# Four-layer transformer forward pass with split-precision attention over eight batches

A Trainium2 kernel in raw Bass, and a series of changes to it. Each change is traced through the code, then its result is given.

The kernel runs a list of stages, and each stage contributes its own instructions to the PE, ACT, DVE, Pool and SP queues. `NormT` normalises eight batches where `norm` is given, transposes them on PE through two alternating banks, `g.pT` and `g.pC`, and lets ACT copy them into `g.hT`; with `split` set, ACT's `high` and Pool's `low` also write a high and a low part into `g.split`. `Project`, `CrossAttention` and `Mlp` then multiply these tokens by weights in two halves of four batches, the first half gated by `half_prev` and the second by `prev`. `CrossAttention` walks eight head pairs, with projections in `g.pS`, transposes and values in `g.pT` and `g.pC`, and output sums kept in `g.acc`. Semaphores order everything; `counts` shares them between stages of one kind, and `Count` adds a base to each waited value.

## The inputs

The reference program's inputs, by name, type and shape:

~~~text
x: float32 [8, 128, 256]
ctx_2048: float32 [8, 128, 256]
mask_Bx1xSxS2_ff0: float32 [8, 1, 128, 128]
mask_1x1xSxS2_fc1: float32 [1, 1, 128, 128]
mask_Bx1xSxS2_ff1: float32 [8, 1, 128, 128]
L0_xattn_Wqkv0: float32 [3072, 128]
L0_xattn_Wqkv1: float32 [3072, 128]
L0_xattn_Winj0: float32 [3072, 128]
L0_xattn_Winj1: float32 [3072, 128]
L0_xattn_Wo: float32 [128, 1024]
L0_xattn_bo: float32 [128]
L0_xattn_r_w_bias: float32 [16, 64]
L1_xattn_Wq: float32 [256, 256]
L1_xattn_bq: float32 [256]
L1_xattn_Wk: float32 [256, 64]
L1_xattn_bk: float32 [64]
L1_xattn_Wv: float32 [256, 64]
L1_xattn_bv: float32 [64]
L1_xattn_Wo: float32 [256, 256]
L1_xattn_bo: float32 [256]
L1_xattn_gamma: float32 [256]
L1_xattn_beta: float32 [256]
L2_xattn_ln1_scale: float32 [256]
L2_xattn_ln1_offset: float32 [256]
L2_xattn_wq1: float32 [256, 2048]
L2_xattn_bq1: float32 [2048]
L2_xattn_wk1: float32 [256, 2048]
L2_xattn_bk1: float32 [2048]
L2_xattn_wv1: float32 [256, 2048]
L2_xattn_bv1: float32 [2048]
L2_xattn_wo1: float32 [2048, 256]
L2_xattn_bo1: float32 [256]
L2_xattn_bias_k1: float32 [1, 1, 16, 128]
L2_xattn_bias_v1: float32 [1, 1, 16, 128]
L2_xattn_ln2_scale: float32 [256]
L2_xattn_ln2_offset: float32 [256]
L2_xattn_wq2: float32 [256, 2048]
L2_xattn_bq2: float32 [2048]
L2_xattn_wk2: float32 [256, 2048]
L2_xattn_bk2: float32 [2048]
L2_xattn_wv2: float32 [256, 2048]
L2_xattn_bv2: float32 [2048]
L2_xattn_wo2: float32 [2048, 256]
L2_xattn_bo2: float32 [256]
L2_xattn_bias_k2: float32 [1, 1, 16, 128]
L2_xattn_bias_v2: float32 [1, 1, 16, 128]
L2_xattn_ln_mlp_scale: float32 [256]
L2_xattn_ln_mlp_offset: float32 [256]
L2_xattn_w_fc1: float32 [256, 1024]
L2_xattn_b_fc1: float32 [1024]
L2_xattn_w_fc2: float32 [1024, 256]
L2_xattn_b_fc2: float32 [256]
L3_xattn_ln1_s: float32 [256]
L3_xattn_ln1_b: float32 [256]
L3_xattn_w_qkv: float32 [256, 768]
L3_xattn_b_qkv: float32 [768]
L3_xattn_w_ao: float32 [256, 256]
L3_xattn_b_ao: float32 [256]
L3_xattn_ln2_s: float32 [256]
L3_xattn_ln2_b: float32 [256]
L3_xattn_w_q: float32 [256, 256]
L3_xattn_b_q: float32 [256]
L3_xattn_w_kv: float32 [256, 512]
L3_xattn_b_kv: float32 [512]
L3_xattn_w_co: float32 [256, 256]
L3_xattn_b_co: float32 [256]
L3_xattn_ln3_s: float32 [256]
L3_xattn_ln3_b: float32 [256]
L3_xattn_w1: float32 [256, 1024]
L3_xattn_b1: float32 [1024]
L3_xattn_w2: float32 [1024, 256]
L3_xattn_b2: float32 [256]
~~~

## The kernel

This version passes the check below. Parts that the changes do not touch are left out, as marked.

~~~python
from contextlib import ExitStack
import numpy as np
import concourse.bass as bass
from concourse import mybir
F32 = mybir.dt.float32
F32R = mybir.dt.float32r
ALU = mybir.AluOpType
ACT = mybir.ActivationFunctionType
AX = mybir.AxisListType
P = 128
B = 8
D = 256
KC = D // P
T = B * P
NPAIR = 8
HALF = T // 2
ROWS = ["l1_bv", "l1_bo", "l1_gamma", "l1_beta", "l2_bo1", "l2_bo2", "l2_b_fc2",
        "l3_bv", "l3_b_ao", "l3_bv2", "l3_b_co", "l3_b2"]
COLS = {}
NCOLS = 0
for _name, _n in [("l0_bo", 1), ("l1_bq", 2), ("l1_bk", 2),
                  ("l2_ln1_scale", 2), ("l2_ln1_offset", 2), ("l2_ln2_scale", 2), ("l2_ln2_offset", 2),
# ... lines 23 to 28 left out
class Shared:
    def __init__(self, nc, ctx, ins):
        self.nc, self.ctx, self.ins = nc, ctx, ins
        self.shared = {}
        def sb(name, shape, dtype=F32):
            return ctx.enter_context(nc.sbuf_tensor(name, shape, dtype))
        def alias(parts, size, name, shape):
            with ExitStack() as inner:
                out = [inner.enter_context(nc.sbuf_tensor(n, dims, F32)) for n, dims in parts]
# ... lines 38 to 73 left out
        self.acc = [ctx.enter_context(nc.psum_tensor(f"acc{i}", [P, 512], F32)) for i in range(4)]
        self.pS = [ctx.enter_context(nc.psum_tensor(f"pS{i}", [P, 512], F32)) for i in range(2)]
        self.pT = ctx.enter_context(nc.psum_tensor("pT", [P, 512], F32))
        self.pC = ctx.enter_context(nc.psum_tensor("pC", [P, 512], F32))
    def row(self, name):
        return self.rows[:, ROWS.index(name), :]
    def col(self, name):
        at, n = COLS[name]
        return self.cols[:, at:at + n]
    def counts(self, kind, **totals):
        out = []
        for name, total in totals.items():
            if (kind, name) not in self.shared:
                self.shared[kind, name] = [self.sem(f"{kind}_{name}"), 0]
            entry = self.shared[kind, name]
# ... lines 89 to 91 left out
    def sem(self, name):
        return self.ctx.enter_context(self.nc.semaphore(name))
class Count:
    def __init__(self, sem, base):
        self.sem, self.base = sem, base
def wait(e, count, value):
    if isinstance(count, Count):
        e.wait_ge(count.sem, count.base + value)
    else:
        e.wait_ge(count, value)
class Ring:
    def __init__(self, kinds, depth):
        self.kinds, self.depth = kinds, depth
    def before(self, n, i):
        m = n - self.depth
        if m < 0:
            if isinstance(i, int) and i == 0:
                return None
            m, i = m + len(self.kinds), i - 1
        kind = self.kinds[m]
        return kind, i * self.kinds.count(kind) + self.kinds[:m + 1].count(kind)
PAIRS = [(0, 0), (0, 1), (1, 0)]
PARTS = [(c, *pair) for c in range(KC) for pair in PAIRS]
class Layer0:
    SCALE = 64 ** -0.5
    QK = [(q, half, chunk) for q in range(2) for half in range(2) for chunk in range(2)]
    PACK = 12 * P + 1
    def __init__(self, g):
# ... lines 120 to 133 left out
        self.w_lo = s("l0_weights_low_ready")
        self.qk_hi = s("l0_q_k_high_ready")
        self.qk_lo = s("l0_q_k_low_ready")
        self.v_full = s("l0_values_in_bank")
        self.v_ready = s("l0_values_ready")
        self.t_full = s("l0_t_bank_full")
        self.pt0 = s("l0_probsT_half0_ready")
        self.pt1 = s("l0_probsT_half1_ready")
        self.c_full = s("l0_c_bank_full")
        self.ctx = s("l0_ctx_ready")
        self.acc_done = s("l0_acc_units_done")
        self.nmax = s("l0_negmax_ready")
        self.rec = s("l0_recip_ready")
        self.norm0 = s("l0_probs_half0_normalised")
        self.norm1 = s("l0_probs_half1_normalised")
        self.f_x = s("l0_sum_ready")
        self.f_mean = s("l0_mean_ready")
        self.f_xc = s("l0_centered_ready")
        self.f_sq = s("l0_square_ready")
        self.f_var = s("l0_var_ready")
        self.f_sd = s("l0_std_ready")
        self.f_rs = s("l0_rstd_ready")
        self.x_done = s("l0_output_ready")
        self.z = g.x[:, :, :]
        self.u = g.hT[:, :, :].rearrange("p c t -> p (c t)").rearrange("p (b l) -> p b l", b=B)
        flat = [[g.split[:, m, k, :, :].rearrange("p c t -> p (c t)") for k in range(2)] for m in range(2)]
        self.zu = [[a.rearrange("p (b l) -> p b l", b=B) for a in parts] for parts in flat]
        self.kz = [a[:, :].rearrange("p (b h l) -> p b h l", b=B, h=2) for a in (g.kz_hi, g.kz_lo)]
# ... lines 162 to 194 left out
    def at(array, p):
        return array[bass.ds(p, 1)].rearrange("a p n -> (a p) n")
    def pe(self, e):
# ... lines 198 to 200 left out
        def claim(n, p):
            need = ring.before(n, p)
            if need is not None:
                e.wait_ge({"dve": self.qk_lo, "act": self.s_free}[need[0]], need[1])
        def project_qk(p, groups=range(8)):
            if groups[0] == 0:
                e.wait_ge(self.w_lo, 4 * (p + 1))
            for n in groups:
                q, half, chunk = self.QK[n]
                claim(n, p)
                if isinstance(p, int) and p == 0 and n < 3:
                    e.wait_ge(self.src_lo, 4 if n < 2 else 8)
                bs, ls = slice(4 * half, 4 * half + 4), slice(chunk * P, chunk * P + P)
# ... lines 214 to 217 left out
        def project_v(b, p):
            if b >= 2:
                e.wait_ge(self.v_ready, 8 * p + b - 1)
            elif not (isinstance(p, int) and p == 0):
                e.wait_ge((self.pt1, self.ctx)[b], 8 * p)
            for j in range(2):
# ... lines 224 to 250 left out
        def context(u, h, p):
# ... lines 252 to 261 left out
            if h == 1:
                mm.then_inc(self.c_full, 1)
        def output(u, p, first):
            e.wait_ge(self.ctx, 8 * p + u + 1)
            if u == 0:
                e.wait_ge(self.wo_loaded, 16 * (p + 1))
            e.matmul(g.acc[u // 2][:, (u % 2) * D:(u % 2) * D + D], self.wo, g.cx[:, u % 2, :],
                     start=first and u % 2 == 0, stop=True, skip_group_check=True)\
                .then_inc(self.acc_done, 1)
        def steps(slots, p, first):
            for s in slots:
                for it in range(2):
# ... lines 274 to 290 left out
        steps(range(B), 0, True)
        def pair(p, first):
            for t in range(4):
                steps([B + t], p - 1, first)
# ... lines 295 to 311 left out
    def var_bank(self, c):
        g = self.g
        return (g.pS[0], g.pS[1], g.pT, g.pC)[c]
    def xs(self, c):
        return self.g.x[:, 2 * c:2 * c + 2, :].rearrange("p b l -> p (b l)")
# ... lines 317 to 327 left out
        def high_weights(k):
            ws = slice(4 * P * k, 4 * P * (k + 1))
            e.activation(g.wS[:, 0, ws], g.wA[:, ws], ACT.Copy).then_inc(self.w_hi, 1)
# ... lines 331 to 395 left out
    def std(self, e, c):
        e.wait_ge(self.f_var, c + 1)
        e.activation(self.g.E[:, c, 0:512], self.var_bank(c)[:, :], ACT.Sqrt, bias=self.eps)\
            .then_inc(self.f_sd, 1)
    def dve(self, e):
# ... lines 401 to 426 left out
        def evacuate_v(b, p):
            e.wait_ge(self.v_full, 8 * p + b + 1)
            e.tensor_copy(g.v[:, b, :], (g.pT, g.pC)[b % 2][:, 0:D]).then_inc(self.v_ready, 1)
# ... lines 430 to 447 left out
        def low_qk(p, groups=range(8)):
            for n in groups:
                q, half, chunk = self.QK[n]
                high = 12 * p + (n if q == 0 else 4 + 2 * (n - 4))
                e.wait_ge(self.qk_hi, high + 1)
                src = bank[n % 2][:, :].rearrange("p (b l) -> p b l", b=4)
                bs, ls = slice(4 * half, 4 * half + 4), slice(chunk * P, chunk * P + P)
# ... lines 455 to 458 left out
                else:
                    for h in range(2):
                        rows = slice(64 * h, 64 * h + 64)
                        if h == 1:
                            e.wait_ge(self.qk_hi, high + 2)
                        i = e.scalar_tensor_tensor(out=self.kz[1][rows, bs, h, ls], in0=src[rows],
                                                   scalar=self.SCALE,
# ... lines 466 to 509 left out
    def pool(self, e):
# ... lines 511 to 515 left out
        def zeros(a, h):
            return a[64 - 64 * h:128 - 64 * h, :, h, :].bitcast(F32)
# ... lines 518 to 531 left out
        def pair(p, more):
            for u in range(B):
                e.wait_ge(self.rec, 16 * p + 2 * u + 1)
                e.tensor_tensor(self.E[:, u % 4, 0, :, :], self.E[:, u % 4, 0, :, :],
                                self.st[:, 3, u % 4, 0, :].unsqueeze(2).broadcast_to([P, 2, D]),
                                ALU.mult).then_inc(self.norm0, 1)
                if more and u >= 4:
                    e.wait_ge(self.w_hi, 2 * p + 3 + (u - 4) // 2)
                    low_weights(u - 4)
# ... lines 541 to 544 left out
GROUPS = B // 2
# ... lines 546 to 559 left out
class NormT:
    def __init__(self, g, name, dst, x_ready, prev, norm=None, split=False):
        self.g, self.dst, self.x_ready, self.prev, self.norm = g, dst, x_ready, prev, norm
        self.split = split
        if split:
            (self.hi, self.lo) = g.counts("norm_t_split", high_ready=B, low_ready=B)
        (self.stats, self.aggr, self.veps, self.rstd, self.h, self.t_full, self.done) = g.counts(
# ... lines 567 to 574 left out
    def sp(self, e):
        pass
    def dve(self, e):
        if not self.norm:
            return
        for k in range(GROUPS + 1):
# ... lines 581 to 590 left out
    def pool(self, e):
        if not self.norm:
            return
        for k in range(GROUPS):
            row_rstd(self, e, k)
            if self.split and k >= 2:
                self.low(e, k - 2)
        if self.split:
            self.low(e, GROUPS - 2)
            self.low(e, GROUPS - 1)
    def low(self, e, k):
        for b in (2 * k, 2 * k + 1):
            wait(e, self.hi, b + 1)
            hi, lo = (self.g.split[:, 1, part, :, b * P:b * P + P] for part in range(2))
            e.tensor_tensor(lo, self.dst[:, :, b * P:b * P + P], hi.bitcast(F32), ALU.subtract)\
                .then_inc(self.lo.sem, 1)
    def pe(self, e):
        g = self.g
        for sem, value in self.prev:
            wait(e, sem, value)
        for b in range(B):
            if self.norm:
                wait(e, self.h, b + 1)
            else:
                wait(e, self.x_ready[0], self.x_ready[1](b))
            if b >= 2:
                wait(e, self.done, b - 1)
            for c in range(KC):
                src = g.hn[:, b % 4, c * P:c * P + P] if self.norm else g.x[:, b, c * P:c * P + P]
                mm = e.transpose(self.banks[b % 2][:, c * P:c * P + P], src, g.ident)
            mm.then_inc(self.t_full.sem, 1)
    def act(self, e):
        g = self.g
        for b in range(B):
            wait(e, self.t_full, b + 1)
            bank = self.banks[b % 2]
            if self.norm:
                scale, offset = self.norm
                for c in range(KC):
                    i = e.activation(self.dst[:, c, b * P:b * P + P], bank[:, c * P:c * P + P],
                                     ACT.Identity, scale=scale[:, c:c + 1], bias=offset[:, c:c + 1])
            else:
                i = e.activation(self.dst[:, :, b * P:b * P + P],
                                 bank[:, 0:D].rearrange("p (c t) -> p c t", c=KC), ACT.Copy)
            i.then_inc(self.done.sem, 1)
            if self.split and b >= 1:
                self.high(e, b - 1)
        if self.split:
            self.high(e, B - 1)
    def high(self, e, b):
        wait(e, self.done, b + 1)
        ts = slice(b * P, b * P + P)
        e.activation(self.g.split[:, 1, 0, :, ts], self.dst[:, :, ts], ACT.Copy).then_inc(self.hi.sem, 1)
    def read_x(self):
        return (self.h, B) if self.norm else (self.t_full, B)
    def drained(self, batches=B):
        return [(self.done, batches)] + ([(self.lo, batches)] if self.split else [])
class SplitContext:
    def __init__(self, g, free):
        self.g, self.free = g, free
        self.hi, self.lo = g.sem("context_high_ready"), g.sem("context_low_ready")
    def sp(self, e):
        pass
    pe = pool = sp
    def act(self, e):
        g = self.g
        for sem, value in self.free:
            wait(e, sem, value)
        for c in range(KC):
            for half in range(2):
                ts = slice(half * HALF, half * HALF + HALF)
                e.activation(g.split[:, 0, 0, c, ts], g.cT[:, c, ts], ACT.Copy).then_inc(self.hi, 1)
    def dve(self, e):
        g = self.g
        for c in range(KC):
            for half in range(2):
                ts = slice(half * HALF, half * HALF + HALF)
                e.wait_ge(self.hi, 2 * c + half + 1)
                e.tensor_tensor(g.split[:, 0, 1, c, ts], g.cT[:, c, ts],
                                g.split[:, 0, 0, c, ts].bitcast(F32), ALU.subtract).then_inc(self.lo, 1)
    def drained(self):
        return [(self.lo, 4)]
class Project:
    def __init__(self, g, name, prev, w_loaded, q_src, kv_src, wq, wk, wv, bq, bk, bv, groups,
                 keys_ahead=False):
        self.g, self.prev, self.w_loaded, self.keys_ahead = g, prev, w_loaded, keys_ahead
        self.srcs, self.ws, self.bs = (kv_src, q_src), (wk, wq), (bk, bq)
        self.kv_src, self.wv, self.bv, self.groups = kv_src, wv, bv, groups
        (self.full, self.qk, self.vs, self.ones) = g.counts(
            "project", projection_in_bank=16, q_k_ready=8, v_ready=B, v_ones_set=2)
        self.qT = g.qT[:, :].rearrange("p (m t) -> p m t", m=2)
        self.kT = g.kT[:, 0:2 * T].rearrange("p (m t) -> p m t", m=2)
        self.vx = g.big[:, 4096:8192].rearrange("p (b g n) -> p b g n", b=B, g=4)
        self.banks = g.acc
    def sp(self, e):
        pass
    def project(self, e, which):
        n = 4 * which
        for half in range(2):
            if half == 1 and not (self.keys_ahead and which == 0):
                for sem, value in self.prev:
                    wait(e, sem, value)
            for m in range(2):
                if n >= 4:
                    wait(e, self.qk, n - 3)
                for c in range(KC):
                    mm = e.matmul(self.banks[n % 4][:, :], self.ws[which][:, c, m * P:m * P + P],
                                  self.srcs[which][:, c, half * HALF:half * HALF + HALF],
                                  start=c == 0, stop=c == KC - 1)
                mm.then_inc(self.full.sem, 1)
                n += 1
    def pe(self, e):
        for sem, value in self.half_prev + self.w_loaded:
            wait(e, sem, value)
        if not self.keys_ahead:
            self.project(e, 0)
        self.project(e, 1)
        width = self.wv.shape[2]
        for b in range(B):
            if b < 4:
                wait(e, self.qk, 5 + b)
            else:
                wait(e, self.vs, b - 3)
            for c in range(KC):
                mm = e.matmul(self.banks[b % 4][:, 0:width], self.kv_src[:, c, b * P:b * P + P],
                              self.wv[:, c, :], start=c == 0, stop=c == KC - 1)
            mm.then_inc(self.full.sem, 1)
    def evacuate(self, e, which):
        n, dst = 4 * which, (self.kT, self.qT)[which]
        for half in range(2):
            for m in range(2):
                wait(e, self.full, n + 1)
                e.activation(dst[:, m, half * HALF:half * HALF + HALF], self.banks[n % 4][:, :],
                             ACT.Identity, bias=self.bs[which][:, m:m + 1]).then_inc(self.qk.sem, 1)
                n += 1
    def act(self, e):
        if not self.keys_ahead:
            self.evacuate(e, 0)
        self.evacuate(e, 1)
# ... lines 730 to 738 left out
    def pool(self, e):
        for sem, value in self.prev:
            wait(e, sem, value)
        e.memset(self.vx[:, :, 0:self.groups, 64:65], 1.0).then_inc(self.ones.sem, 1)
        wait(e, self.ones, 1)
        e.memset(self.vx[:, :, 0:self.groups, 65:128], 0.0).then_inc(self.ones.sem, 1)
    def drained(self):
        return [(self.qk, 8), (self.vs, B), (self.ones, 2)]
class SmallHeads:
    def __init__(self, g, name, project, hd, scale, multiply, masks_ready):
# ... lines 749 to 757 left out
        self.N = B * self.G
        (self.keys, self.s_full, self.scaled, self.masked, self.min, self.exp,
         self.t_full, self.pt, self.c_full, self.rec, self.done) = g.counts(
            "small_heads", keys_masked=self.N, scores_in_bank=self.N,
# ... lines 762 to 778 left out
    def sp(self, e):
        pass
    def unit(self, n):
        b, gr = divmod(n, self.G)
        return b, gr, gr // self.per_tile, 4 * (gr % self.per_tile)
# ... lines 784 to 804 left out
    def mul_mask(self, b):
        b = 0 if self.one_mask else b
        return self.g.mask[:, b, :].unsqueeze(1).broadcast_to([P, 4, P])
    def amask(self, b):
        b = 0 if self.one_mask else b
        return self.g.amask[:, b, :].unsqueeze(1).broadcast_to([P, 4, P])
    def pe(self, e):
        g = self.g
        for sem, value in self.q_ready:
            wait(e, sem, value)
        for s in range(self.N + 4):
            if s < self.N:
                n = s
                b, _, m, _ = self.unit(n)
                wait(e, self.keys, n + 1)
                if n >= 2:
                    wait(e, self.scaled, n - 1)
                e.matmul(self.bS[n % 2][:, :], self.qT[:, m, b * P:b * P + P], self.km[:, n % 3],
                         start=True, stop=True).then_inc(self.s_full.sem, 1)
            n = s - 3
            if 0 <= n < self.N:
                wait(e, self.exp, n + 1)
                if n >= 2:
                    wait(e, self.pt, n - 1)
                for j in range(4):
                    mm = e.transpose(self.bT[n % 2][:, j * P:j * P + P], self.E[:, n % 4, j, :],
                                     g.ident)
                mm.then_inc(self.t_full.sem, 1)
            n = s - 4
            if 0 <= n < self.N:
                b, gr, _, _ = self.unit(n)
                if n == 0:
                    for sem, value in self.v_ready:
                        wait(e, sem, value)
                wait(e, self.pt, n + 1)
                if n >= 2:
                    wait(e, self.done, n - 1)
                for j in range(4):
                    mm = e.matmul(self.bC[n % 2][:, j * P:j * P + P], self.PT[:, n % 2, j, :],
                                  self.vx[:, b, 0 if self.hd == 8 else gr, :], start=True, stop=True)
                mm.then_inc(self.c_full.sem, 1)
    def act(self, e):
        for s in range(self.N + 2):
            n = s - 2
            if n >= 0:
                wait(e, self.t_full, n + 1)
                e.activation(self.PT[:, n % 2], self.bT[n % 2][:, :]
                             .rearrange("p (j t) -> p j t", j=4), ACT.Copy).then_inc(self.pt.sem, 1)
            n = s
            if n < self.N:
                wait(e, self.min, n + 1)
                if n >= 4:
                    wait(e, self.t_full, n - 3)
                for j in range(4):
                    i = e.activation(self.E[:, n % 4, j, :], self.sm[:, n % 4, j, :], ACT.Exp,
                                     bias=self.mn[:, n % 4, j:j + 1], scale=-1.0)
                i.then_inc(self.exp.sem, 1)
    def dve(self, e):
        g, hd = self.g, self.hd
        for sem, value in self.masks_ready:
            wait(e, sem, value)
        for s in range(self.N + 5):
            n = s
            if n < self.N:
                b = self.unit(n)[0]
                wait(e, self.s_full, n + 1)
                if n >= 4:
                    wait(e, self.exp, n - 3)
                e.scalar_tensor_tensor(out=self.sm[:, n % 4],
                                       in0=self.bS[n % 2][:, :].rearrange("p (j t) -> p j t", j=4),
# ... lines 875 to 897 left out
    def drained(self):
        return [(self.done, self.N), (self.pt, self.N)]
class OutProject:
    def __init__(self, g, name, prev, heads, wo, bo, x_read, w_loaded):
        self.g, self.prev, self.heads, self.wo, self.bo = g, prev, heads, wo, bo
        self.x_read, self.w_loaded = x_read, w_loaded
# ... lines 904 to 908 left out
    def sp(self, e):
        pass
    def pool(self, e):
        pass
# ... lines 913 to 917 left out
    def pe(self, e):
        g = self.g
        for sem, value in self.prev + self.w_loaded:
            wait(e, sem, value)
        for s in range(B + 1):
            if s < B:
                b = s
                if b >= 2:
                    wait(e, self.cx, b - 1)
                for c in range(KC):
                    mm = e.transpose(self.bT[b % 2][:, c * P:c * P + P], g.v[:, b, c * P:c * P + P],
                                     g.ident)
                mm.then_inc(self.t_full.sem, 1)
            b = s - 1
            if b >= 0:
                wait(e, self.cx, b + 1)
                if b >= 2:
                    wait(e, self.x, b - 1)
                for c in range(KC):
                    mm = e.matmul(self.bO[b % 2][:, 0:D], g.cx[:, b % 2, c * P:c * P + P],
                                  self.wo[:, c, :], start=c == 0, stop=c == KC - 1)
                mm.then_inc(self.o_full.sem, 1)
    def act(self, e):
        g = self.g
        for b in range(B):
            wait(e, self.t_full, b + 1)
            if b >= 2:
                wait(e, self.o_full, b - 1)
            e.activation(g.cx[:, b % 2, :], self.bT[b % 2][:, 0:D], ACT.Copy).then_inc(self.cx.sem, 1)
# ... lines 947 to 953 left out
    def drained(self):
        return [(self.x, B), (self.cx, B)]
# ... lines 956 to 965 left out
    def sp(self, e):
        pass
# ... lines 968 to 985 left out
    def pool(self, e):
        for k in range(GROUPS):
            row_rstd(self, e, k)
class Mlp:
    def __init__(self, g, name, prev, func, b1, b2, x_read, ins_names, w_free):
        self.g, self.prev, self.func, self.b1, self.b2, self.x_read = g, prev, func, b1, b2, x_read
        self.ins_names, self.w_free = ins_names, w_free
        (self.w_loaded, self.xb, self.f_full, self.gelu, self.o_full, self.x) = g.counts(
# ... lines 994 to 997 left out
    def sp(self, e):
        pass
    def load(self, e):
        g = self.g
        for sem, value in self.w_free:
            wait(e, sem, value)
        e.dma_start(g.w1[:, :, :], g.ins[self.ins_names[0]]).then_inc(self.w_loaded.sem, 16)
        e.dma_start(g.w2[:, :, :], g.ins[self.ins_names[1]]).then_inc(self.w_loaded.sem, 16)
    def pool(self, e):
        wait(e, *self.x_read)
        for b in range(B):
            e.tensor_tensor(self.g.x[:, b, :], self.g.x[:, b, :], self.b2, ALU.add)\
                .then_inc(self.xb.sem, 1)
    def pe(self, e):
        g = self.g
        wait(e, self.w_loaded, 32)
        n = 0
        for half in range(2):
            for sem, value in (self.half_prev, self.prev)[half]:
                wait(e, sem, value)
            for f in range(8):
                if n >= 4:
                    wait(e, self.gelu, n - 3)
                for c in range(KC):
                    mm = e.matmul(g.acc[n % 4][:, :], g.w1[:, c, f * P:f * P + P],
                                  g.hT[:, c, half * HALF:half * HALF + HALF],
                                  start=c == 0, stop=c == KC - 1)
                mm.then_inc(self.f_full.sem, 1)
                n += 1
        for b in range(B):
            wait(e, self.gelu, 8 if b < 4 else 16)
            if b >= 4:
                wait(e, self.x, b - 3)
            for f in range(8):
                mm = e.matmul(self.bO[b % 4][:, 0:D], self.gT[:, f, b * P:b * P + P], g.w2[:, f, :],
                              start=f == 0, stop=f == 7)
            mm.then_inc(self.o_full.sem, 1)
    def act(self, e):
        n = 0
        for half in range(2):
            for f in range(8):
                wait(e, self.f_full, n + 1)
                e.activation(self.gT[:, f, half * HALF:half * HALF + HALF], self.g.acc[n % 4][:, :],
                             self.func, bias=self.b1[:, f:f + 1]).then_inc(self.gelu.sem, 1)
                n += 1
# ... lines 1043 to 1049 left out
    def drained(self):
        return [(self.x, B), (self.gelu, 16)]
class CrossAttention:
    SCALE = 128 ** -0.5
    PACK = 3 * KC * D + 6
    def __init__(self, g, name, layer, prev, x_read, bo, w_free, wo_free):
        self.g, self.layer, self.prev, self.x_read, self.bo = g, layer, prev, x_read, bo
        self.w_free, self.wo_free = w_free, wo_free
        (self.w_loaded, self.bv_loaded, self.wo_loaded, self.bvx, self.bk, self.xb,
# ... lines 1059 to 1088 left out
    def sources(self):
        return (self.g.ins[f"{k}{self.layer}"] for k in ("l2_w_", "l2_bv_", "l2_wo_"))
# ... lines 1091 to 1096 left out
            wait(e, sem, value)
        self.load_wo(e, wo[0:1].rearrange("a p n -> (a p) n"))
    def load_w(self, e, w, rows):
        g = self.g
        e.dma_start(g.wA[:, 0:self.PACK], w).then_inc(self.w_loaded.sem, 16)
        e.dma_start(g.bv[:, :, :].rearrange("p k n -> p (k n)"), rows.broadcast_to([P, 2 * D]))\
            .then_inc(self.bv_loaded.sem, 16)
    def project(self, e, which, p=0):
        g = self.g
        if which == 0:
            wait(e, self.w_lo, 2 * p + 1)
        n = 4 * which
        for half in range(2):
            if which == 1 and isinstance(p, int) and p == 0:
                for sem, value in (self.half_prev, self.prev)[half]:
                    wait(e, sem, value)
            for h in range(2):
                self.claim(e, n, p)
                for i, (c, kw, ks) in enumerate(PARTS):
                    mm = e.matmul(g.pS[n % 2][:, :], self.w[:, kw, 1 - which, c, h * P:h * P + P],
                                  g.split[:, which, ks, c, half * HALF:half * HALF + HALF],
                                  start=i == 0, stop=i == len(PARTS) - 1)
                mm.then_inc(self.s_full.sem, 1)
                n += 1
    def claim(self, e, n, p):
        need = self.ring.before(n, p)
        if need is not None:
            wait(e, self.s_free, need[1])
    def evacuate(self, e, which, p=0):
        n = 4 * which
        for half in range(2):
            for h in range(2):
                wait(e, self.s_full, 16 * p + n + 1)
                bank = self.g.pS[n % 2]
                if which == 0:
                    i = e.activation(self.kT[:, h, 4 * half:4 * half + 4, 0:P],
                                     bank[:, :].rearrange("p (b t) -> p b t", b=4),
                                     ACT.Identity, bias=self.bias[:, 2 + h:3 + h])
                else:
                    if n == 4:
                        wait(e, self.q_bias, p + 1)
                    i = e.activation(self.qT[:, h, half * HALF:half * HALF + HALF], bank[:, :],
                                     ACT.Identity, bias=self.qb[:, h:h + 1], scale=self.SCALE)
                i.then_inc(self.s_free.sem, 1)
                n += 1
    def load_wo(self, e, wo):
        e.dma_start(self.g.wB[:, :], wo).then_inc(self.wo_loaded.sem, 16)
    def pe(self, e):
        g = self.g
        bank = g.pS
        def project_v(b, p):
            if b >= 2:
                wait(e, self.v_ready, 8 * p + b - 1)
            elif not (isinstance(p, int) and p == 0):
                wait(e, (self.pt, self.ctx)[b], 8 * p)
            if b == 0:
                wait(e, self.w_lo, 2 * p + 2)
            for i, (c, kw, ks) in enumerate(PARTS):
                mm = e.matmul((g.pT, g.pC)[b % 2][:, 0:D], g.split[:, 0, ks, c, b * P:b * P + P],
                              self.w[:, kw, 2, c, :], start=i == 0, stop=i == len(PARTS) - 1)
            mm.then_inc(self.v_full.sem, 1)
# ... lines 1158 to 1167 left out
        def transposes(u, p):
            wait(e, self.norm, 8 * p + u + 1)
            if u == 0:
                wait(e, self.v_ready, 8 * p + 7)
            if not (isinstance(p, int) and p == 0 and u == 0):
                wait(e, self.pt, 8 * p + u)
            for h in range(2):
                mm = e.transpose(g.pT[:, h * P:h * P + P], self.E[:, u % 4, h, 0:P], g.ident)
            mm.then_inc(self.t_full.sem, 1)
        def context(u, p):
            wait(e, self.pt, 8 * p + u + 1)
            if u == 0:
                wait(e, self.v_ready, 8 * p + 8)
            if not (isinstance(p, int) and p == 0 and u == 0):
                wait(e, self.ctx, 8 * p + u)
            for h in range(2):
                mm = e.matmul(g.pC[:, h * P:h * P + P], g.v[:, u, h * P:h * P + P],
                              self.PT[:, u % 2, h, :], start=True, stop=True)
            mm.then_inc(self.c_full.sem, 1)
        def output(u, p, first):
            wait(e, self.ctx, 8 * p + u + 1)
            if u == 0:
                wait(e, self.wo_loaded, 16 * (p + 1))
            for h in range(2):
                mm = e.matmul(g.acc[u // 2][:, (u % 2) * D:(u % 2) * D + D],
                              g.cx[:, u % 2, h * P:h * P + P], self.wo[:, h, :],
                              start=first and h == 0 and u % 2 == 0, stop=True,
                              skip_group_check=True)
            mm.then_inc(self.acc_done.sem, 1)
        def steps(slots, p, first):
            for s in slots:
                if s < B:
# ... lines 1200 to 1212 left out
        steps(range(B), 0, True)
        def pair(p, first):
            steps(range(B, B + 1), p - 1, first)
            self.project(e, 0, p)
# ... lines 1217 to 1225 left out
    def act(self, e):
        g = self.g
        bank = g.pS
        def exps(u, p):
            wait(e, self.nmax, 8 * p + u + 1)
            if not isinstance(p, int) or p > 0 or u >= 4:
                wait(e, self.t_full, 8 * p + u - 3)
                wait(e, self.norm, 8 * p + u - 3)
            for h in range(2):
                i = e.activation(self.E[:, u % 4, h, :], bank[u % 2][:, h * (P + 1):(h + 1) * (P + 1)],
                                 ACT.Exp, bias=self.st[:, 1, u % 4, h:h + 1],
                                 accum_out=self.st[:, 2, u % 4, h:h + 1])
            i.then_inc(self.s_free.sem, 1)
        def evacuate_t(u, p):
            wait(e, self.t_full, 8 * p + u + 1)
            e.activation(self.PT[:, u % 2], g.pT[:, 0:D].rearrange("p (h t) -> p h t", h=2),
                         ACT.Copy).then_inc(self.pt.sem, 1)
        def steps(slots, p):
            for s in slots:
                if 0 <= s - 2 < B:
                    evacuate_t(s - 2, p)
                if s < B:
                    exps(s, p)
        self.evacuate(e, 1)
        steps(range(B), 0)
        with e.Fori(1, NPAIR) as p:
            steps(range(B, B + 1), p - 1)
            self.evacuate(e, 0, p)
            self.evacuate(e, 1, p)
            steps(range(B + 1, B + 4), p - 1)
            steps(range(B), p)
        steps(range(B, B + 4), NPAIR - 1)
# ... lines 1258 to 1322 left out
    def pool(self, e):
# ... lines 1324 to 1330 left out
        with e.Fori(1, NPAIR) as p:
            self.prepare(e, p)
            self.learnt_keys(e)
    def high(self, e, start, end):
        e.tensor_copy(self.g.wS[:, 0, start:end], self.g.wA[:, start:end]).then_inc(self.w_hi.sem, 1)
    def prepare(self, e, p):
# ... lines 1337 to 1348 left out
        e.tensor_tensor(g.wS[:, 1, 0:qk], g.wA[:, 0:qk], g.wS[:, 0, 0:qk].bitcast(F32),
                        ALU.subtract).then_inc(self.w_lo.sem, 1)
        if not (isinstance(p, int) and p == 0):
            wait(e, self.s_full, 16 * p)
        wait(e, self.w_hi, 2 * p + 2)
# ... lines 1354 to 1359 left out
    def drained(self):
        return [(self.x, B)]
# ... lines 1362 to 1379 left out
        def _(e):
            for s in stages:
                s.pe(e)
        @block.scalar
        def _(e):
            for s in stages:
                s.act(e)
        @block.vector
        def _(e):
            for s in stages:
                s.dve(e)
        @block.gpsimd
        def _(e):
            for s in stages:
                s.pool(e)
class Loads:
    def __init__(self, g, name, loads, free=()):
        self.g, self.loads, self.free = g, loads, free
        self.sem = g.sem(f"{name}_loaded")
# ... lines 1399 to 1403 left out
    def pe(self, e):
        pass
    act = dve = pool = pe
    def done(self):
        return [(self.sem, 16 * len(self.loads))]
class AdditiveMask:
    def __init__(self, g, name, loaded, free):
        self.g, self.loaded, self.free = g, loaded, free
        self.sem = g.sem(f"{name}_amask_ready")
    def pool(self, e):
        for sem, value in self.loaded + self.free:
            wait(e, sem, value)
        e.tensor_scalar(self.g.amask[:, :, :], self.g.mask[:, :, :], -1.0, 10000.0, ALU.add, ALU.mult)\
            .then_inc(self.sem, 1)
    def pe(self, e):
        pass
    act = dve = sp = pe
    def done(self):
        return [(self.sem, 1)]
def plan(g, stop):
    ins, col, row = g.ins, g.col, g.row
    by_batch = lambda sem: (sem, lambda b: b + 1)
    w1 = g.w1[:, :, :].rearrange("p c n -> p (c n)")
    l1_loads = Loads(g, "l1", [(w1[:, 0:1792], ins["l1_w"]), (g.mask[:, :, :], ins["mask0"])])
    l0 = Layer0(g)
    stages = [InputLoads(l0), l1_loads, l0]
    x_l0 = (l0.x_done, lambda b: 2 * (b // 2) + 2)
    l0_end = [(l0.f_sd, 4)]
    if stop and stop[0] == "0":
        return stages, (x_l0[0], [x_l0[1](b) for b in range(B)])
    wq, wk = (w1[:, i:i + 512].rearrange("p (c n) -> p c n", c=KC) for i in (0, 512))
    wv = w1[:, 1024:1280].rearrange("p (c n) -> p c n", c=KC)
    wo = w1[:, 1280:1792].rearrange("p (c n) -> p c n", c=KC)
    t1 = NormT(g, "transpose_l1", g.hT, x_l0, l0_end)
    p1 = Project(g, "l1_p", t1.drained(), l1_loads.done(), g.hT, g.cT, wq, wk, wv, col("l1_bq"),
                 col("l1_bk"), row("l1_bv"), 1, keys_ahead=True)
    a1 = SmallHeads(g, "l1_a", p1, 8, 8 ** -0.5, False, l1_loads.done())
    o1 = OutProject(g, "l1_o", a1.drained(), 8, wo, row("l1_bo"), t1.read_x(), [])
    n1 = NormRows(g, "l1_n", by_batch(o1.x), 1e-6, row("l1_gamma"), row("l1_beta"))
    split = SplitContext(g, [(l0.acc_done, 64), (l0.f_x, 4)])
    keys1 = KeysAhead(p1, l1_loads.done() + [(l0.f_xc, 4)])
    t2 = NormT(g, "l2_t1", g.hT, by_batch(n1.x), o1.drained(), (col("l2_ln1_scale"), col("l2_ln1_offset")),
               True)
    a2 = CrossAttention(g, "l2_a1", 0, t2.drained() + split.drained(), t2.read_x(), row("l2_bo1"),
                        [(l0.acc_done, 64)], [])
    keys2 = KeysAhead(a2, o1.drained() + [(a1.keys, a1.N)] + split.drained())
    p1.half_prev = t1.drained(B // 2)
    stages += [keys1, t1, split, FirstPair(a2), p1, BiasAhead(o1), a1, o1, keys2, n1]
    if stop and stop[0] == "1":
        return stages, (n1.x, list(range(1, B + 1)))
    masks = Loads(g, "l3_masks", [(g.mask[:, 0, :], ins["mask1"])], a1.drained())
    t3 = NormT(g, "l2_t2", g.hT, by_batch(a2.x), a2.drained(), (col("l2_ln2_scale"), col("l2_ln2_offset")),
               True)
    a3 = CrossAttention(g, "l2_a2", 1, t3.drained(), t3.read_x(), row("l2_bo2"),
                        [(a2.v_ready, 64)], [(a2.acc_done, 64)])
    t4 = NormT(g, "l2_t3", g.hT, by_batch(a3.x), a3.drained(),
               (col("l2_ln_mlp_scale"), col("l2_ln_mlp_offset")))
    m2 = Mlp(g, "l2_m", t4.drained(), ACT.Gelu, col("l2_b_fc1"), row("l2_b_fc2"), t4.read_x(),
             ("l2_w1", "l2_w2"), o1.drained())
    keys3 = KeysAhead(a3, [(a2.s_free, 16 * NPAIR)])
    a2.half_prev, a3.half_prev, m2.half_prev = (
        t.drained(B // 2) for t in (t2, t3, t4))
    stages += [masks, t2, MlpLoads(m2), a2, FirstPair(a3), keys3, t3, a3, t4, m2]
    if stop and stop[0] == "2":
        return stages, (m2.x, list(range(1, B + 1)))
    wa = g.wA[:, :]
    wc = g.wC[:, :]
    s_loads = Loads(g, "l3_self", [(wa, ins["l3_self"])], [(a3.acc_done, 64)])
    c_loads = Loads(g, "l3_cross", [(wc, ins["l3_cross"])])
    am1 = AdditiveMask(g, "l3_self", masks.done(), [])
    three = lambda w, n: w[:, 0:KC * n].rearrange("p (c n) -> p c n", c=KC)
    wqkv, wao = three(wa, 3 * D), wa[:, 1536:2048].rearrange("p (c n) -> p c n", c=KC)
    wq3, wkv3 = three(wc, D), wc[:, 512:1536].rearrange("p (c n) -> p c n", c=KC)
    wco = wc[:, 1536:2048].rearrange("p (c n) -> p c n", c=KC)
    t5 = NormT(g, "l3_t1", g.hT, by_batch(m2.x), m2.drained(), (col("l3_ln1_s"), col("l3_ln1_b")))
    p5 = Project(g, "l3_p1", t5.drained(), s_loads.done(), g.hT, g.hT, wqkv[:, :, 0:D],
                 wqkv[:, :, D:2 * D], wqkv[:, :, 2 * D:3 * D], col("l3_bq"), col("l3_bk"),
                 row("l3_bv"), 4)
    a5 = SmallHeads(g, "l3_a1", p5, 16, 0.25, True, masks.done() + am1.done())
    a5.one_mask = True
    o5 = OutProject(g, "l3_o1", a5.drained(), 16, wao, row("l3_b_ao"), t5.read_x(), [])
    masks2 = Loads(g, "l3_masks2", [(g.mask[:, :, :], ins["mask2"])], a5.drained())
    am2 = AdditiveMask(g, "l3_cross", masks2.done(), a5.drained())
    t6 = NormT(g, "l3_t2", g.hT, by_batch(o5.x), o5.drained(), (col("l3_ln2_s"), col("l3_ln2_b")))
    p6 = Project(g, "l3_p2", t6.drained(), c_loads.done(), g.hT, g.cT, wq3, wkv3[:, :, 0:D],
                 wkv3[:, :, D:2 * D], col("l3_bq2"), col("l3_bk2"), row("l3_bv2"), 4, keys_ahead=True)
    a6 = SmallHeads(g, "l3_a2", p6, 16, 0.25, True, masks2.done() + am2.done())
    o6 = OutProject(g, "l3_o2", a6.drained(), 16, wco, row("l3_b_co"), t6.read_x(), [])
    t7 = NormT(g, "l3_t3", g.hT, by_batch(o6.x), o6.drained(), (col("l3_ln3_s"), col("l3_ln3_b")))
    m3 = Mlp(g, "l3_m", t7.drained(), ACT.Gelu_apprx_tanh, col("l3_b1"), row("l3_b2"), t7.read_x(),
             ("l3_w1", "l3_w2"), [(m2.x, B)])
    keys6 = KeysAhead(p6, c_loads.done() + a5.drained() + [(a5.keys, a5.N), (o5.cx, B)])
    p5.half_prev, p6.half_prev, m3.half_prev = (
        t.drained(B // 2) for t in (t5, t6, t7))
    stages += [s_loads, c_loads, MlpLoads(m3), am1, t5, p5, BiasAhead(o5), a5, o5, keys6, masks2, am2,
               t6, p6,
               BiasAhead(o6), a6, o6, t7, m3]
    return stages, (m3.x, list(range(1, B + 1)))
class InputLoads:
    def __init__(self, stage):
        self.stage = stage
    def sp(self, e):
        self.stage.load_inputs(e)
    def pe(self, e):
        pass
    act = dve = pool = pe
class KeysAhead:
    def __init__(self, stage, prev):
        self.stage, self.prev = stage, prev
    def pe(self, e):
        for sem, value in self.prev:
            wait(e, sem, value)
        self.stage.project(e, 0)
    def act(self, e):
        self.stage.evacuate(e, 0)
    def pool(self, e):
        pass
    dve = sp = pool
class BiasAhead:
    def __init__(self, stage):
        self.stage = stage
    def pool(self, e):
        self.stage.add_bias(e)
    def pe(self, e):
        pass
    act = dve = sp = pe
class FirstPair:
    def __init__(self, stage):
        self.stage = stage
    def sp(self, e):
        self.stage.load_first(e)
    def pool(self, e):
        self.stage.prepare(e, 0)
    def pe(self, e):
        pass
    act = dve = pe
class MlpLoads:
    def __init__(self, mlp):
        self.mlp = mlp
    def sp(self, e):
        self.mlp.load(e)
    def pe(self, e):
        pass
# ... lines 1547 to 1603 left out
def kernel(**inputs):
# ... lines 1605 to 1608 left out
    ins = {k: nc.dram_tensor("in_" + k, a.shape, F32, kind="ExternalInput").ap() for k, a in arrays.items()}
    out = nc.dram_tensor("out", (B, P, D), F32, kind="ExternalOutput").ap()
# ... lines 1611 to 1614 left out
~~~

## The check

Each version is built for the chip and then run in the instruction-level simulator with its race detector on. The run must end, and the outputs must be finite and agree with the reference within bounds. A version can fail by a data race (a PSUM bank conflict among them), a semaphore race, a deadlock, NaN or inf, wrong values, a read of memory that it has not written, or a refusal by the build. The simulator fills memory that was never written with NaN and refuses most reads of bytes that still belong to an earlier tile.

## Change 1, to the kernel above

This one passes the check and is taken as given; some later changes start from it.

~~~diff
--- before.py
+++ after.py
@@ -143,6 +143,7 @@
         self.ctx = s("l0_ctx_ready")
         self.acc_done = s("l0_acc_units_done")
         self.nmax = s("l0_negmax_ready")
+        self.exp = s("l0_exp_ready")
         self.rec = s("l0_recip_ready")
         self.norm0 = s("l0_probs_half0_normalised")
         self.norm1 = s("l0_probs_half1_normalised")
@@ -1107,7 +1108,7 @@
             wait(e, self.w_lo, 2 * p + 1)
         n = 4 * which
         for half in range(2):
-            if which == 1 and isinstance(p, int) and p == 0:
+            if which == 1 and isinstance(p, int):
                 for sem, value in (self.half_prev, self.prev)[half]:
                     wait(e, sem, value)
             for h in range(2):
@@ -1447,7 +1448,7 @@
     a2 = CrossAttention(g, "l2_a1", 0, t2.drained() + split.drained(), t2.read_x(), row("l2_bo1"),
                         [(l0.acc_done, 64)], [])
     keys2 = KeysAhead(a2, o1.drained() + [(a1.keys, a1.N)] + split.drained())
-    p1.half_prev = t1.drained(B // 2)
+    p1.half_prev = t1.drained(4)
     stages += [keys1, t1, split, FirstPair(a2), p1, BiasAhead(o1), a1, o1, keys2, n1]
     if stop and stop[0] == "1":
         return stages, (n1.x, list(range(1, B + 1)))
@@ -1461,8 +1462,7 @@
     m2 = Mlp(g, "l2_m", t4.drained(), ACT.Gelu, col("l2_b_fc1"), row("l2_b_fc2"), t4.read_x(),
              ("l2_w1", "l2_w2"), o1.drained())
     keys3 = KeysAhead(a3, [(a2.s_free, 16 * NPAIR)])
-    a2.half_prev, a3.half_prev, m2.half_prev = (
-        t.drained(B // 2) for t in (t2, t3, t4))
+    a2.half_prev, a3.half_prev, m2.half_prev = t2.drained(4), t3.drained(4), t4.drained(4)
     stages += [masks, t2, MlpLoads(m2), a2, FirstPair(a3), keys3, t3, a3, t4, m2]
     if stop and stop[0] == "2":
         return stages, (m2.x, list(range(1, B + 1)))
@@ -1493,8 +1493,7 @@
     m3 = Mlp(g, "l3_m", t7.drained(), ACT.Gelu_apprx_tanh, col("l3_b1"), row("l3_b2"), t7.read_x(),
              ("l3_w1", "l3_w2"), [(m2.x, B)])
     keys6 = KeysAhead(p6, c_loads.done() + a5.drained() + [(a5.keys, a5.N), (o5.cx, B)])
-    p5.half_prev, p6.half_prev, m3.half_prev = (
-        t.drained(B // 2) for t in (t5, t6, t7))
+    p5.half_prev, p6.half_prev, m3.half_prev = t5.drained(4), t6.drained(4), t7.drained(4)
     stages += [s_loads, c_loads, MlpLoads(m3), am1, t5, p5, BiasAhead(o5), a5, o5, keys6, masks2, am2,
                t6, p6,
                BiasAhead(o6), a6, o6, t7, m3]
~~~

## Change 2, on top of change 1

~~~diff
--- before.py
+++ after.py
@@ -606,10 +606,12 @@
             e.tensor_tensor(lo, self.dst[:, :, b * P:b * P + P], hi.bitcast(F32), ALU.subtract)\
                 .then_inc(self.lo.sem, 1)
     def pe(self, e):
-        g = self.g
         for sem, value in self.prev:
             wait(e, sem, value)
-        for b in range(B):
+        self.transpose(e, range(B // 2))
+    def transpose(self, e, batches):
+        g = self.g
+        for b in batches:
             if self.norm:
                 wait(e, self.h, b + 1)
             else:
@@ -623,6 +625,8 @@
     def act(self, e):
         g = self.g
         for b in range(B):
+            if self.split and b == B // 2:
+                self.high(e, b - 1)
             wait(e, self.t_full, b + 1)
             bank = self.banks[b % 2]
             if self.norm:
@@ -634,7 +638,7 @@
                 i = e.activation(self.dst[:, :, b * P:b * P + P],
                                  bank[:, 0:D].rearrange("p (c t) -> p c t", c=KC), ACT.Copy)
             i.then_inc(self.done.sem, 1)
-            if self.split and b >= 1:
+            if self.split and b not in (0, B // 2):
                 self.high(e, b - 1)
         if self.split:
             self.high(e, B - 1)
@@ -688,6 +692,8 @@
     def project(self, e, which):
         n = 4 * which
         for half in range(2):
+            if half == 1 and which == self.keys_ahead:
+                self.source.transpose(e, range(B // 2, B))
             if half == 1 and not (self.keys_ahead and which == 0):
                 for sem, value in self.prev:
                     wait(e, sem, value)
@@ -1017,6 +1023,8 @@
             for sem, value in (self.half_prev, self.prev)[half]:
                 wait(e, sem, value)
             for f in range(8):
+                if n == 4:
+                    self.source.transpose(e, range(B // 2, B))
                 if n >= 4:
                     wait(e, self.gelu, n - 3)
                 for c in range(KC):
@@ -1108,6 +1116,8 @@
             wait(e, self.w_lo, 2 * p + 1)
         n = 4 * which
         for half in range(2):
+            if which == 1 and half == 1 and isinstance(p, int):
+                self.source.transpose(e, range(B // 2, B))
             if which == 1 and isinstance(p, int):
                 for sem, value in (self.half_prev, self.prev)[half]:
                     wait(e, sem, value)
@@ -1421,6 +1431,8 @@
     act = dve = sp = pe
     def done(self):
         return [(self.sem, 1)]
+def follow(stage, source):
+    stage.source, stage.half_prev = source, source.drained(B // 2)
 def plan(g, stop):
     ins, col, row = g.ins, g.col, g.row
     by_batch = lambda sem: (sem, lambda b: b + 1)
@@ -1448,7 +1460,7 @@
     a2 = CrossAttention(g, "l2_a1", 0, t2.drained() + split.drained(), t2.read_x(), row("l2_bo1"),
                         [(l0.acc_done, 64)], [])
     keys2 = KeysAhead(a2, o1.drained() + [(a1.keys, a1.N)] + split.drained())
-    p1.half_prev = t1.drained(4)
+    follow(p1, t1)
     stages += [keys1, t1, split, FirstPair(a2), p1, BiasAhead(o1), a1, o1, keys2, n1]
     if stop and stop[0] == "1":
         return stages, (n1.x, list(range(1, B + 1)))
@@ -1462,7 +1474,8 @@
     m2 = Mlp(g, "l2_m", t4.drained(), ACT.Gelu, col("l2_b_fc1"), row("l2_b_fc2"), t4.read_x(),
              ("l2_w1", "l2_w2"), o1.drained())
     keys3 = KeysAhead(a3, [(a2.s_free, 16 * NPAIR)])
-    a2.half_prev, a3.half_prev, m2.half_prev = t2.drained(4), t3.drained(4), t4.drained(4)
+    for stage, source in ((a2, t2), (a3, t3), (m2, t4)):
+        follow(stage, source)
     stages += [masks, t2, MlpLoads(m2), a2, FirstPair(a3), keys3, t3, a3, t4, m2]
     if stop and stop[0] == "2":
         return stages, (m2.x, list(range(1, B + 1)))
@@ -1493,7 +1506,8 @@
     m3 = Mlp(g, "l3_m", t7.drained(), ACT.Gelu_apprx_tanh, col("l3_b1"), row("l3_b2"), t7.read_x(),
              ("l3_w1", "l3_w2"), [(m2.x, B)])
     keys6 = KeysAhead(p6, c_loads.done() + a5.drained() + [(a5.keys, a5.N), (o5.cx, B)])
-    p5.half_prev, p6.half_prev, m3.half_prev = t5.drained(4), t6.drained(4), t7.drained(4)
+    for stage, source in ((p5, t5), (p6, t6), (m3, t7)):
+        follow(stage, source)
     stages += [s_loads, c_loads, MlpLoads(m3), am1, t5, p5, BiasAhead(o5), a5, o5, keys6, masks2, am2,
                t6, p6,
                BiasAhead(o6), a6, o6, t7, m3]
~~~

The change moves the second half of each `NormT`'s PE transposes into the following projection through `source.transpose`, and reorders `high` in `NormT.act` to match. Two things are to be checked: whether `half_prev`'s counts of `done` and `lo` can be reached before the later transposes are issued, and whether `CrossAttention.project` issues those transposes exactly once over all values of `p` it receives.

`NormT.pe` queues batches 0 to 3. ACT's first four trips raise `done` to 4. `high` covers batches 0 to 2 at b = 1, 2, 3, and batch 3 at the top of trip 4, ahead of that trip's `t_full` wait. `hi` reaches 4, and `low(0)` and `low(1)` bring `lo` to 4, so `half_prev` opens without batch 4.

`pair(p, first)` hands `first` with `p - 1` to `steps`, and `output` puts it into `start=`. The call finishing pair 0 needs the True of `steps(range(B), 0, True)`, so it is traced apart with p the int 1. There `isinstance(p, int)` holds, and batches 4 to 7 are transposed again, their `h` and `done` waits long met. Batch 5 writes `g.pC`, where `context` left a pair 0 product that DVE reads into `g.cx`. `context` reclaims that bank through `self.ctx`; `transpose` has no such wait. PE writes and DVE reads one bank unordered, a collision in the Trainium skill's "PSUM — Partial Sum Buffer". The four surplus `t_full` counts would also mislead `t3`, a later stage.

Verdict: it fails with a data race.

Result: the version failed with a data race.

~~~text
PsumBankConflict: PSUM bank conflict (core 0): PE WRITE(pC) and the earlier DVE READ(pC) both use PSUM bank 7, partitions 0-31, and nothing orders them: the earlier instruction is DVE instruction #1068 and engine PE is only synchronized with DVE instructions through #1065. Two engines may not access one 2048-byte PSUM bank within the same 32-partition quadrant at the same time, reads included and whether or not their bytes overlap (here partitions 0-127 on DVE and 0-127 on PE): the bank is one single-ported RAM per partition and the hardware does not arbitrate. On trn2 the NEFF runs to completion and NRT reports TRAINIUM_NC_ERROR_TYPE_PSUM_COLLISION (NRT_EXEC_COMPLETED_WITH_ERR, code 1004), a colliding read can return corrupted data and a colliding Activation or DVE write is mostly dropped; measured for every pairing of a PE write, an Activation read or write and a DVE read or write in one block, clean across quadrants and across banks. Order the two with a semaphore wait, or put them on different banks. (neuron-cc's scheduler fences such pairs, in a pass concourse does not run; Tile serializes the accesses to each PSUM bank.)
[cut]
~~~

## Change 3, to the kernel above

~~~diff
--- before.py
+++ after.py
@@ -1010,11 +1010,11 @@
                 .then_inc(self.xb.sem, 1)
     def pe(self, e):
         g = self.g
+        for sem, value in self.prev:
+            wait(e, sem, value)
         wait(e, self.w_loaded, 32)
         n = 0
         for half in range(2):
-            for sem, value in (self.half_prev, self.prev)[half]:
-                wait(e, sem, value)
             for f in range(8):
                 if n >= 4:
                     wait(e, self.gelu, n - 3)
@@ -1106,11 +1106,8 @@
         if which == 0:
             wait(e, self.w_lo, 2 * p + 1)
         n = 4 * which
-        for half in range(2):
-            if which == 1 and isinstance(p, int) and p == 0:
-                for sem, value in (self.half_prev, self.prev)[half]:
-                    wait(e, sem, value)
-            for h in range(2):
+        for h in range(2):
+            for half in range(2):
                 self.claim(e, n, p)
                 for i, (c, kw, ks) in enumerate(PARTS):
                     mm = e.matmul(g.pS[n % 2][:, :], self.w[:, kw, 1 - which, c, h * P:h * P + P],
@@ -1124,8 +1121,8 @@
             wait(e, self.s_free, need[1])
     def evacuate(self, e, which, p=0):
         n = 4 * which
-        for half in range(2):
-            for h in range(2):
+        for h in range(2):
+            for half in range(2):
                 wait(e, self.s_full, 16 * p + n + 1)
                 bank = self.g.pS[n % 2]
                 if which == 0:
~~~

The change makes `h` the outer and `half` the inner loop in `CrossAttention.project` and `evacuate`, removes the query waits there, and has `Mlp.pe` wait on all of `prev` first. Two things are to be checked: whether `evacuate` reads each `g.pS` bank into the slice that `project` computed there, and whether query matmuls read `g.split[:, 1]` only after `NormT` has written it.

`project` and `evacuate` both start n at `4 * which` and now both run `h` outside `half`, so n = 4·which + 2h + half on either side. `evacuate` waits for `s_full` at 16p + n + 1, reads `g.pS[n % 2]`, and stores to the slice of the same h and half. `claim(e, n, p)` goes by n and p, not by h or half. The banks match, and `Mlp.pe` waiting for all of `prev` first is only stricter.

A query matmul reads `g.split[:, 1, ks, c, ...]`; part 1 is Pool's `low`, counted by `lo`. The deleted loop held PE's wait for `lo`. PE still passes `h` and `done` in `t2.pe` and `s_free` in `claim`. `h` counts normalised rows, which need `row_rstd`; Pool's loop runs `low(1)`, the writer of batches 2 and 3, after `row_rstd` for k = 3. The second entry of `PARTS`, `(0, 0, 1)`, reads tokens 0 to 511 of the low part, so it covers batch 2 with nothing ordering it behind Pool's write. Unit n = 5 exposes batches 4 to 7 likewise, but it is queued later.

Verdict: it fails with a data race.

Result: the version failed with a data race.

~~~text
RaceCondition: Single-core race (core 0)
READ(split_sources) without proper synchronization with prior op WRITE(split_sources) which is Pool instruction #207, but this READ is only synchronized with Pool instructions through #206.
Prior Instruction I-11118 :  PL TensorTensor wait:S[norm_t_split_high_ready]>=3 out=[dt.float32r@split_sources_set+6400:[[8192, 128], [1024, 2], [1, 128]]] in=[dt.float32@hT_set+256:[[2048, 128], [1024, 2], [1, 128]], dt.float32@split_sources_set+4352:[[8192, 128], [1024, 2], [1, 128]]] op=AluOpType.subtract  update:S[norm_t_split_low_ready]++1
[cut]
~~~

## Change 4, on top of change 1

~~~diff
--- before.py
+++ after.py
@@ -143,7 +143,6 @@
         self.ctx = s("l0_ctx_ready")
         self.acc_done = s("l0_acc_units_done")
         self.nmax = s("l0_negmax_ready")
-        self.exp = s("l0_exp_ready")
         self.rec = s("l0_recip_ready")
         self.norm0 = s("l0_probs_half0_normalised")
         self.norm1 = s("l0_probs_half1_normalised")
@@ -606,10 +605,12 @@
             e.tensor_tensor(lo, self.dst[:, :, b * P:b * P + P], hi.bitcast(F32), ALU.subtract)\
                 .then_inc(self.lo.sem, 1)
     def pe(self, e):
-        g = self.g
         for sem, value in self.prev:
             wait(e, sem, value)
-        for b in range(B):
+        self.transpose(e, range(B // 2))
+    def transpose(self, e, batches):
+        g = self.g
+        for b in batches:
             if self.norm:
                 wait(e, self.h, b + 1)
             else:
@@ -623,6 +624,8 @@
     def act(self, e):
         g = self.g
         for b in range(B):
+            if self.split and b == B // 2:
+                self.high(e, b - 1)
             wait(e, self.t_full, b + 1)
             bank = self.banks[b % 2]
             if self.norm:
@@ -634,7 +637,7 @@
                 i = e.activation(self.dst[:, :, b * P:b * P + P],
                                  bank[:, 0:D].rearrange("p (c t) -> p c t", c=KC), ACT.Copy)
             i.then_inc(self.done.sem, 1)
-            if self.split and b >= 1:
+            if self.split and b not in (0, B // 2):
                 self.high(e, b - 1)
         if self.split:
             self.high(e, B - 1)
@@ -688,6 +691,8 @@
     def project(self, e, which):
         n = 4 * which
         for half in range(2):
+            if half == 1 and which == self.keys_ahead:
+                self.source.transpose(e, range(B // 2, B))
             if half == 1 and not (self.keys_ahead and which == 0):
                 for sem, value in self.prev:
                     wait(e, sem, value)
@@ -1017,6 +1022,8 @@
             for sem, value in (self.half_prev, self.prev)[half]:
                 wait(e, sem, value)
             for f in range(8):
+                if n == 4:
+                    self.source.transpose(e, range(B // 2, B))
                 if n >= 4:
                     wait(e, self.gelu, n - 3)
                 for c in range(KC):
@@ -1108,7 +1115,10 @@
             wait(e, self.w_lo, 2 * p + 1)
         n = 4 * which
         for half in range(2):
-            if which == 1 and isinstance(p, int):
+            first = which == 1 and isinstance(p, int) and p == 0
+            if first and half == 1:
+                self.source.transpose(e, range(B // 2, B))
+            if first:
                 for sem, value in (self.half_prev, self.prev)[half]:
                     wait(e, sem, value)
             for h in range(2):
@@ -1421,6 +1431,8 @@
     act = dve = sp = pe
     def done(self):
         return [(self.sem, 1)]
+def follow(stage, source):
+    stage.source, stage.half_prev = source, source.drained(B // 2)
 def plan(g, stop):
     ins, col, row = g.ins, g.col, g.row
     by_batch = lambda sem: (sem, lambda b: b + 1)
@@ -1448,7 +1460,7 @@
     a2 = CrossAttention(g, "l2_a1", 0, t2.drained() + split.drained(), t2.read_x(), row("l2_bo1"),
                         [(l0.acc_done, 64)], [])
     keys2 = KeysAhead(a2, o1.drained() + [(a1.keys, a1.N)] + split.drained())
-    p1.half_prev = t1.drained(4)
+    follow(p1, t1)
     stages += [keys1, t1, split, FirstPair(a2), p1, BiasAhead(o1), a1, o1, keys2, n1]
     if stop and stop[0] == "1":
         return stages, (n1.x, list(range(1, B + 1)))
@@ -1462,7 +1474,8 @@
     m2 = Mlp(g, "l2_m", t4.drained(), ACT.Gelu, col("l2_b_fc1"), row("l2_b_fc2"), t4.read_x(),
              ("l2_w1", "l2_w2"), o1.drained())
     keys3 = KeysAhead(a3, [(a2.s_free, 16 * NPAIR)])
-    a2.half_prev, a3.half_prev, m2.half_prev = t2.drained(4), t3.drained(4), t4.drained(4)
+    for stage, source in ((a2, t2), (a3, t3), (m2, t4)):
+        follow(stage, source)
     stages += [masks, t2, MlpLoads(m2), a2, FirstPair(a3), keys3, t3, a3, t4, m2]
     if stop and stop[0] == "2":
         return stages, (m2.x, list(range(1, B + 1)))
@@ -1493,7 +1506,8 @@
     m3 = Mlp(g, "l3_m", t7.drained(), ACT.Gelu_apprx_tanh, col("l3_b1"), row("l3_b2"), t7.read_x(),
              ("l3_w1", "l3_w2"), [(m2.x, B)])
     keys6 = KeysAhead(p6, c_loads.done() + a5.drained() + [(a5.keys, a5.N), (o5.cx, B)])
-    p5.half_prev, p6.half_prev, m3.half_prev = t5.drained(4), t6.drained(4), t7.drained(4)
+    for stage, source in ((p5, t5), (p6, t6), (m3, t7)):
+        follow(stage, source)
     stages += [s_loads, c_loads, MlpLoads(m3), am1, t5, p5, BiasAhead(o5), a5, o5, keys6, masks2, am2,
                t6, p6,
                BiasAhead(o6), a6, o6, t7, m3]
~~~

The change moves the second half of each `NormT`'s PE transposes into the following projection, at `p == 0` only in `CrossAttention`, reorders `high`, and removes `l0_exp_ready`. Two things are to be checked: whether `done` and `lo` can reach `half_prev`'s counts before the later transposes are issued, and whether every `NormT` batch is transposed exactly once, into banks no projection is using.

With `split`, `high` runs for batches 0, 1, 2 at b = 1, 2, 3, for 3 at the top of trip 4 before `wait(e, self.t_full, b + 1)`, for 4, 5, 6 after trips 5, 6, 7, and for 7 after the loop. Each batch adds one to `hi`. Four transposes therefore give `done` = 4 and `hi` = 4, and `low(0)` and `low(1)` give `lo` = 4, so `half_prev` opens on the first half alone.

`follow` binds seven `NormT` objects to p1, a2, a3, m2, p5, p6 and m3. `which == self.keys_ahead` selects the query in p1 and p6 and the keys in p5, each with a single half 1. In `Mlp`, n = 4 occurs once. In `CrossAttention`, `first` needs a query at p = 0, which ACT matches with one `self.evacuate(e, 1)`. Each call precedes the waits on ACT's later evacuations: `claim` for the third query unit, `qk` at 5 in p1 and p6 and at 1 in p5, `gelu` at n = 4. ACT thus finishes the transposes first. They use `g.pT` and `g.pC`, while the projections use `g.pS` or `g.acc`.

Verdict: it passes the check.

Result: the version passed the check.

## Change 5, on top of change 4

~~~diff
--- before.py
+++ after.py
@@ -143,6 +143,7 @@
         self.ctx = s("l0_ctx_ready")
         self.acc_done = s("l0_acc_units_done")
         self.nmax = s("l0_negmax_ready")
+        self.exp = s("l0_exp_ready")
         self.rec = s("l0_recip_ready")
         self.norm0 = s("l0_probs_half0_normalised")
         self.norm1 = s("l0_probs_half1_normalised")
@@ -637,7 +638,7 @@
                 i = e.activation(self.dst[:, :, b * P:b * P + P],
                                  bank[:, 0:D].rearrange("p (c t) -> p c t", c=KC), ACT.Copy)
             i.then_inc(self.done.sem, 1)
-            if self.split and b not in (0, B // 2):
+            if self.split and b >= 1:
                 self.high(e, b - 1)
         if self.split:
             self.high(e, B - 1)
~~~

The change adds a semaphore `l0_exp_ready` and makes `NormT.act` call `high(e, b - 1)` after every batch from 1 on, keeping the call ahead of batch `B // 2`. Two things are to be checked: whether the allocation of `l0_exp_ready` stays within the semaphores available, and whether each value of `hi` that `low` waits for implies that batch's high part in `g.split` is written.

`counts` keys its semaphores by `(kind, name)`, so stages that repeat a kind add none, and printed lines name fewer than a hundred. One more for `l0_exp_ready` stays under the 256 on the core, of which some are reserved (the Trainium skill, "Trainium Architecture — The Big Picture").

`low` takes `hi` at b + 1 as proof that batch b is written. ACT now calls `high(3)` at the top of trip 4, making `hi` 4, and again after trip 4's `done`, making it 5 with batch 4 unwritten. PE queues batch 4's transpose only after its `half_prev` wait for `lo` = 4, which the last instruction of `low(1)` raises. Pool is then parked in `low(2)`, waiting for `hi` = 5.

The repeated `high(3)` releases it. ACT still has to wait for `t_full` 6, run batch 5's two activations, and only then issue `high(4)`. Pool meanwhile reads `g.split[:, 1, 0, :, 512:640]`, bytes `t2` has not yet written. `hi` would also end `t2` at 9 against a total of 8 and mislead `t3`, but that stage follows.

Verdict: it reads memory that it has not written, or goes out of bounds.

Result: the version read memory that it had not written, or went out of bounds.

~~~text
RuntimeError: Attempt to read data for sbuf tensor split_sources (id: 7) accessed memory that's potentially conflicting with
  - big (line 37, 
~~~
